# A change to a kernel

A Trainium2 kernel in Tile for eight cores. Each change is traced through the code before it is run; then its result is given, and at the end why.

## The inputs

From the reference program:

~~~python
kernel_name = 'mk_conv_preact_d2_conv_nchw128_7b6f99'
~~~

The reference program's inputs, by name, type and shape, before any split over the cores:

~~~text
x: bfloat16 [16, 128, 64, 64]
L0_conv_w_is: bfloat16 [512, 128]
L0_conv_b_is: bfloat16 [512]
L0_conv_w_ss: bfloat16 [512, 128, 2]
L0_conv_b_ss: bfloat16 [512]
L1_conv_pre_w: bfloat16 [4, 128]
L1_conv_pre_b: bfloat16 [4]
L1_conv_q_weights: bfloat16 [2, 4, 3]
L1_conv_post_w: bfloat16 [128, 4]
L1_conv_post_b: bfloat16 [128]
~~~

## The kernel

This version passes the check below. Lines that stand in the diff are not repeated here, as marked.

~~~python
import math
import ml_dtypes
import numpy as np
import concourse.bass as bass
from concourse import mybir
from concourse.libnrt import PhysicalAddress, get_dma_mask_from_physical, logical_to_physical_core_id
BF = mybir.dt.bfloat16
F32 = mybir.dt.float32
# ... lines 9 to 21 stand in the diff
    return {"x": (("core_a", "core_b", "hbm"), None, None, None)}
def _bit(i, w):
    return (i >> (3 - w)) & 1
def _cnot_perm(r):
    perm = []
    for i in range(16):
        b = [_bit(i, w) for w in range(4)]
        for w in range(4):
            if b[w]:
                b[(w + r) % 4] ^= 1
        perm.append(b[0] * 8 + b[1] * 4 + b[2] * 2 + b[3])
    return perm
def _consts():
    c1, c2 = _cnot_perm(1), _cnot_perm(2)
    inv1 = [0] * 16
    for i, v in enumerate(c1):
        inv1[v] = i
    coef = np.zeros((16, 2, 4, 16), np.float32)
    off = np.zeros((16, 2, 4, 16), np.float32)
    def ry(a, b):
        if a == b:
            return 0.5, math.pi / 2
        return (-0.5, 0.0) if a == 0 else (0.5, 0.0)
    for p in range(16):
        for j in range(16):
            for w in range(4):
                coef[p, 0, w, j], off[p, 0, w, j] = ry(_bit(inv1[p], w), _bit(j, w))
                coef[p, 1, w, j], off[p, 1, w, j] = ry(_bit(j, w), _bit(p, w))
    beta = np.zeros((16, 16, 24), np.float32)
    for p in range(16):
        for j in range(16):
            for w in range(4):
                beta[p, j, 12 + 3 * w] += 0.5 * (2 * _bit(p, w) - 1)
                beta[p, j, 3 * w + 2] += 0.5 * (2 * _bit(inv1[p], w) - 1)
                beta[p, j, 3 * w] += 0.5 * (2 * _bit(j, w) - 1)
    sgn = np.zeros((5, 128), np.float32)
    for k in range(128):
        i = k % 16
        for w in range(4):
            sgn[w, k] = 1 - 2 * _bit(c2[i], w)
        sgn[4, k] = 1.0
    group = np.zeros((128, 128), np.float32)
    for a in range(128):
        group[a, a // 4 * 4:a // 4 * 4 + 4] = 0.25
    mask = np.zeros((128, 8), np.float32)
    for a in range(128):
        mask[a, a // 16] = 1.0
    gm = np.zeros((128, 4), np.float32)
    for a in range(128):
        gm[a, a // 32] = 1.0
    c128 = np.concatenate([group, mask, np.full((128, 1), -0.5, np.float32), gm], 1)
    c16 = np.concatenate([coef.reshape(16, -1) / (2 * math.pi), off.reshape(16, -1) / (2 * math.pi),
                          beta.reshape(16, -1) / (2 * math.pi)], 1).astype(np.float32)
    ind = np.zeros((128, 4, HW), np.float32)
    for r in range(8):
        g = r % 4
        ind[r, SLOTS.index(g)] = 1.0 if g == GATE_G else 0.5
    return c128, c16, sgn, ind.reshape(128, -1), np.concatenate([np.eye(128, dtype=np.float32) * v for v in (1.0, 0.5, 0.25)], 1)
def kernel(tc, ins, outs):
    nc = tc.nc
    out = outs[0]
    c128_np, c16_np, sgn_np, ind_np, eye_np = _consts()
    cst = dict(
        c128=nc.inline_tensor(c128_np, name="c128"), c16=nc.inline_tensor(c16_np, name="c16"),
        sgn=nc.inline_tensor(sgn_np, name="sgn"), ind=nc.inline_tensor(ind_np.astype(ml_dtypes.bfloat16), name="ind"),
        eye=nc.inline_tensor(eye_np.astype(ml_dtypes.bfloat16), name="eye"))
    with tc.sbuf_pool(name="sb", bufs=1) as pool, tc.psum_pool(name="ps", bufs=1) as pp:
        land = [pool.tile([128, 7, NPIX], BF, name=f"land{b}") for b in range(2)]
        with tc.collective(replica_groups=[list(range(8))], shared_outs=[l[:] for l in land], sems=2 * NP) as cc:
            k = _Kernel(tc, nc, ins, pool, pp, cst)
            k.load()
            k.run()
            k.tail(0)
            k.finish_recurrence()
            _send(tc, nc, cc, out, k.xn[0], land[0], 0)
            k.tail(1)
            _send(tc, nc, cc, out, k.xn[1], land[1], 1)
def _send(tc, nc, cc, out, ob, land, b):
    def phys(base, r, node):
        return PhysicalAddress.from_phys(logical_to_physical_core_id(base + r, node), node_id=node)
    flat = [out[i].rearrange("c h w -> c (h w)") for i in range(16)]
    for arm in tc.SwitchCoreId([mybir.EngineType.Pool, mybir.EngineType.SP], n=256):
        r = arm.logical % 8
        base = arm.logical - r
        node = arm.node_id_4
        if r:
            p0 = phys(base, 0, node)
            m = get_dma_mask_from_physical(arm.pa.phys, p0.phys)
            for k in range(NP):
                s = slice(k * PW, (k + 1) * PW)
                cc.remote_dma(land[:, r - 1, s], ob[:, s], remote_sem=cc.sems[b * NP + k],
                              pid=p0.pnc, routing_id=p0.rid, dma_engine_mask=m)
        else:
            if b == 0:
                cc.wait_entry_barrier(synchronizes=[land[:]])
            tot = sum(bin(get_dma_mask_from_physical(phys(base, s, node).phys, arm.pa.phys)).count("1") for s in range(1, 8))
            for k in range(NP):
                s = slice(k * PW, (k + 1) * PW)
                nc.sync.dma_start(out=flat[b][:, s], in_=ob[:, s])
            for k in range(NP):
                s = slice(k * PW, (k + 1) * PW)
                cc.wait_inc(cc.sems[b * NP + k], tot, acquire=[land[:, :, s]])
                for q in range(7):
                    nc.sync.dma_start(out=flat[2 * (q + 1) + b][:, s], in_=land[:, q, s])
def _span(t):
    lo, hi = max(0, t - 63), min(63, t)
# ... lines 128 to 133 stand in the diff
        self.V, self.A, self.G, self.T = nc.vector, nc.scalar, nc.gpsimd, nc.tensor
        sbt = self.sbt
        self.xs = [sbt(f"xs{b}", [128, NPIX], BF) for b in range(2)]
        self.xn = [sbt(f"xn{b}", [128, NPIX], BF) for b in range(2)]
        self.hb = [sbt(f"hb{b}", [128, 66 * PIT], BF) for b in range(2)]
        self.bank = [[pp.tile([128, 512], F32, name=f"bk{b}{k}") for k in range(4)] for b in range(2)]
        self.F = [self.bank[b][0][:, 0:HW] for b in range(2)]
        self.IG = [self.bank[b][1][:, 0:2 * HW].rearrange("p (g r) -> p g r", g=2) for b in range(2)]
        self.O = [self.bank[b][2][:, 0:HW] for b in range(2)]
        self.E = [self.bank[b][3][:, 0:2 * HW].rearrange("p (g r) -> p g r", g=2) for b in range(2)]
        self.tf = [sbt(f"tf{b}", [128, HW]) for b in range(2)]
        self.tig = [sbt(f"tig{b}", [128, 2, HW]) for b in range(2)]
        self.to = [sbt(f"to{b}", [128, HW]) for b in range(2)]
        self.u = [sbt(f"u{b}", [128, HW]) for b in range(2)]
        self.tt = [sbt(f"tt{b}", [128, HW]) for b in range(2)]
        self.th = [sbt(f"th{b}", [128, HW]) for b in range(2)]
        self.st = [sbt(f"st{b}", [128, 16, 6]) for b in range(2)]
        self.st2 = [sbt(f"st2{b}", [128, 17, 6]) for b in range(2)]
        self.mv = [None, None]
    def sbt(self, name, shape, dt=F32):
        return self.pool.tile(shape, dt, name=name)
    def load(self):
        nc, ins, sbt, cst, G, V = self.nc, self.ins, self.sbt, self.cst, self.G, self.V
        x = ins["x"]
        ld = nc.sync.dma_start
        self.A.preload_act_table_set("silu_and_others")
# ... lines 160 to 165 stand in the diff
        self.gmat, self.mask, self.mhalf, self.gm = c128[:, 0:128], c128[:, 128:136], c128[:, 136:137], c128[:, 137:141]
        load_x(0, (3072, 4096))
        eyes = sbt("eye_s", [128, 3, 128], BF)
        ld(out=eyes[:].rearrange("p a b -> p (a b)"), in_=cst["eye"][:])
        self.eye, self.eye2, self.eye4 = (eyes[:, k, :] for k in range(3))
        self.wis_n = sbt("wis_n", [128, 4, 128], BF)
        ld(out=self.wis_n[:], in_=ins["L0_conv_w_is"].rearrange("(g o) i -> o g i", g=4))
        self.brow = sbt("brow", [128, 128], BF)
        V.memset(self.brow[:], 0.0)
        ld(out=self.brow[0:4, :], in_=ins["L0_conv_b_is"].rearrange("(g o) -> g o", g=4))
        ld(out=self.brow[4:8, :], in_=ins["L0_conv_b_ss"].rearrange("(g o) -> g o", g=4))
        self.wss_n = sbt("wss_n", [128, 4, 256], BF)
        ld(out=self.wss_n[:], in_=ins["L0_conv_w_ss"].rearrange("(g o) i k -> o g (i k)", g=4))
        self.ind = sbt("ind_s", [128, 4, HW], BF)
        ld(out=self.ind[:].rearrange("p a b -> p (a b)"), in_=cst["ind"][:])
        load_x(1, (0, 1024, 2048, 3072, 4096))
        for b in range(2):
            V.memset(self.hb[b][:, 0:PIT], 0.0)
            V.memset(self.hb[b][:, 0:65 * PIT].rearrange("p (r w) -> p r w", w=PIT)[:, :, 0:1], 0.0)
            V.memset(self.E[b], 0.0)
        self.ones = sbt("ones", [128, 128], BF)
# ... lines 187 to 205 stand in the diff
    def act_sums(self, b, o, n, acc):
        A = self.A
# ... lines 208 to 231 stand in the diff
    def double_piece(self, b, k):
        s = slice(k * 1024, (k + 1) * 1024)
        self.V.tensor_scalar(out=self.xs[b][:, s], in0=self.xs[b][:, s], scalar1=2.0, scalar2=None, op0=ALU.mult)
    def yadd(self, eng, b, r, n):
        hv = self.hb[b][:, (r + 1) * PIT:(r + n + 1) * PIT].rearrange("p (r w) -> p r w", w=PIT)[:, :, 1:PIT]
# ... lines 237 to 253 stand in the diff
            return
        lo, hi, n = _span(t)
        L = slice(lo, hi + 1)
        left = _dg(self.hb[b], (lo + 1) * PIT + (t - lo), n, PIT - 1)
        above = _dg(self.hb[b], lo * PIT + (t - lo) + 1, n, PIT - 1)
        for g, dst, last in ((GATE_F, self.F[b][:, L], True), (GATE_I, self.IG[b][:, 0, L], False),
                             (GATE_G, self.IG[b][:, 1, L], True), (GATE_O, self.O[b][:, L], True)):
            T.matmul(dst, lhsT=self.wss[:, 0, g, :], rhs=above, start=False, stop=False)
            T.matmul(dst, lhsT=self.wss[:, 1, g, :], rhs=left, start=False, stop=last)
    def gate_f(self, b, t):
        lo, hi, n = _span(t)
        L = slice(lo, hi + 1)
        self.A.activation(out=self.tf[b][:, L], in_=self.F[b][:, L], func=ACTF.Tanh)
    def gate_ig(self, b, t):
        lo, hi, n = _span(t)
        L = slice(lo, hi + 1)
        self.A.activation(out=self.tig[b][:, :, L], in_=self.IG[b][:, :, L], func=ACTF.Tanh)
    def gate_o(self, b, t):
        lo, hi, n = _span(t)
        L = slice(lo, hi + 1)
        self.A.activation(out=self.to[b][:, L], in_=self.O[b][:, L], func=ACTF.Tanh)
    def cell_u(self, b, t):
        lo, hi, n = _span(t)
        L = slice(lo, hi + 1)
        self.V.scalar_tensor_tensor(out=self.u[b][:, L], in0=self.tf[b][:, L], scalar=1.0, in1=self.E[b][:, t % 2, L], op0=ALU.add, op1=ALU.mult)
    def cell_t(self, b, t):
        lo, hi, n = _span(t)
        L = slice(lo, hi + 1)
        self.V.scalar_tensor_tensor(out=self.tt[b][:, L], in0=self.tig[b][:, 0, L], scalar=1.0, in1=self.tig[b][:, 1, L], op0=ALU.add, op1=ALU.mult)
    def cell_e(self, b, t):
        lo, hi, n = _span(t)
        L = slice(lo, hi + 1)
        self.V.scalar_tensor_tensor(out=self.E[b][:, (t + 1) % 2, L], in0=self.u[b][:, L], scalar=0.5, in1=self.tt[b][:, L], op0=ALU.mult, op1=ALU.add)
    def cell_th(self, b, t):
        lo, hi, n = _span(t)
        L = slice(lo, hi + 1)
        self.A.activation(out=self.th[b][:, L], in_=self.E[b][:, (t + 1) % 2, L], func=ACTF.Tanh, scale=0.5)
    def cell_h(self, b, t):
        lo, hi, n = _span(t)
        L = slice(lo, hi + 1)
        hout = _dg(self.hb[b], (lo + 1) * PIT + (t - lo) + 1, n, PIT - 1)
        self.V.scalar_tensor_tensor(out=hout, in0=self.to[b][:, L], scalar=1.0, in1=self.th[b][:, L], op0=ALU.add, op1=ALU.mult)
# ... lines 296 to 303 stand in the diff
            self._weights(0)
            self.mv[0] = self.stats_finish(self.st[0][:, 0:12, :], self.bank[0][3][:, 256:258], "n1_0", 1e-5, acc, 0.75)
# ... lines 306 to 404 stand in the diff
        if part == 0:
            self.wis = sbt("wis", [128, 4, 128], BF)
            self.wss = sbt("wss", [128, 2, 4, 128], BF)
            for g in range(4):
                T.matmul(pt[0][:, g, :], lhsT=self.wis_n[:, g, :], rhs=self.eye if g == GATE_G else self.eye2, start=True, stop=True)
            A.copy(out=self.wis[:], in_=pt[0])
            return
        for k in range(2):
            for g in range(4):
                T.matmul(pt[1 + k][:, g, :], lhsT=self.wss_n[:, g, :].rearrange("p (i k) -> p i k", k=2)[:, :, k],
                         rhs=self.eye2 if g == GATE_G else self.eye4, start=True, stop=True)
            A.copy(out=self.wss[:, k], in_=pt[1 + k])
    def _quantum_steps(self):
        V, A, G, T, sbt = self.V, self.A, self.G, self.T, self.sbt
        c16, bank = self.c16, self.bank
        self.prewT = sbt("prewT", [128, 4])
        self.gpost = sbt("gpost", [128, 4, 128], BF)
        gpS = sbt("gpS", [128, 128])
        self.pb8 = sbt("pb8", [128, 2, 4])
        self.ublk = [sbt(f"ublk{h}", [128, 128], BF) for h in range(2)]
        qw = sbt("qw", [16, 24])
        ang = sbt("ang", [16, 160])
        angk = sbt("angk", [16, 160])
        bt = sbt("bt", [16, 16, 24])
        sn = sbt("sn", [16, 160])
        kk = sbt("kk", [16, 2, 2, 16])
        wk = sbt("wk", [16, 2, 16])
        wrep = sbt("wrep", [16, 2, 8, 16])
        wc = [sbt(f"wc{c}", [16, 16]) for c in range(2)]
# ... lines 434 to 485 stand in the diff
        y = self.xs[b]
        self.yadd(V, b, 63, 1)
        self.stats_piece(self.st2, b, 16, 63 * HW, HW)
        nm, rs = self.stats_finish(self.st2[b][:], B[3][:, 256:258], f"n2_{b}", 4e-5)
        pm = sbt(f"pm{b}", [128, 2, 4])
        prew8 = self.prewT[:].unsqueeze(1).to_broadcast([128, 2, 4])
        V.tensor_scalar(out=pm[:], in0=prew8, scalar1=nm[:], scalar2=None, op0=ALU.mult)
        pwb = sbt(f"pwb{b}", [128, 2, 4], BF)
        V.tensor_scalar(out=pwb[:], in0=prew8, scalar1=rs[:], scalar2=None, op0=ALU.mult)
        nb = sbt(f"nb{b}", [128, 2, 4], BF)
        V.scalar_tensor_tensor(out=nb[:], in0=pm[:], scalar=rs[:], in1=self.pb8[:], op0=ALU.mult, op1=ALU.add)
        qk = sbt(f"qk{b}", [128, 32, 2, 4])
        sc = sbt(f"sc{b}", [128, 32, 2, 4])
        ab = sbt(f"ab{b}", [128, 2, 32, 2, 2])
        s16 = sbt(f"s16_{b}", [128, 32, 4, 4], BF)
        sTs = sbt(f"sTs{b}", [128, 4, 128], BF)
        P = sbt(f"P{b}", [128, 4, 2, 128], BF)
        nbf = nb[:].rearrange("p c w -> p (c w)").unsqueeze(1)
        def angles(bk, lo, hi):
            n = hi - lo
            xq = bk[:, 0:8 * n].rearrange("p (n e) -> p n e", e=8)
            T.matmul(bk[:, 0:8 * n], lhsT=self.eye, rhs=self.zero[:, 0:8 * n], start=True, stop=False)
            for k in range(n):
                T.matmul(xq[:, k], lhsT=y[:, (lo + k) * 128:(lo + k + 1) * 128], rhs=pwb[:], start=False, stop=False)
            T.matmul(xq, lhsT=self.ones[:], rhs=nbf.to_broadcast([128, n, 8]), start=False, stop=True)
            xv = xq.rearrange("p n (c w) -> p n c w", c=2)
            V.tensor_scalar(out=qk[:, lo:hi], in0=xv, scalar1=MAGIC, scalar2=None, op0=ALU.add)
            V.scalar_tensor_tensor(out=qk[:, lo:hi], in0=qk[:, lo:hi], scalar=MAGIC, in1=xv, op0=ALU.subtract, op1=ALU.subtract)
            A.activation(out=sc[:, lo:hi], in_=qk[:, lo:hi], func=ACTF.Sin, scale=-TWO_PI)
        def kron(lo, hi):
            n = hi - lo
            scv = sc[:, lo:hi]
            for e in range(2):
                V.tensor_tensor(out=ab[:, e, lo:hi], in0=scv[:, :, :, 2 * e:2 * e + 1].to_broadcast([128, n, 2, 2]),
                                in1=scv[:, :, :, 2 * e + 1].unsqueeze(2).to_broadcast([128, n, 2, 2]), op=ALU.mult)
        def state(j):
            J = slice(8 * j, 8 * j + 8)
            abv = ab[:, :, J].rearrange("p e n c d -> p e n (c d)")
            V.tensor_tensor(out=s16[:, J], in0=abv[:, 0].unsqueeze(3).to_broadcast([128, 8, 4, 4]),
                            in1=abv[:, 1].unsqueeze(2).to_broadcast([128, 8, 4, 4]), op=ALU.mult)
            sT = B[2][:].bitcast(BF)[:, 0:128]
            T.transpose(sT, s16[:, J].rearrange("p a c d -> p (a c d)"), self.eye)
            A.copy(out=sTs[:, j], in_=sT)
        def prob(j):
            psi = B[1][:, 0:256].rearrange("p (h n) -> p h n", h=2)
            for h in range(2):
                T.matmul(psi[:, h], lhsT=self.ublk[h][:], rhs=sTs[:, j], start=True, stop=True)
            A.activation(out=P[:, j], in_=psi, func=ACTF.Square)
        def post(j):
            s0, s1 = slice(j * 1024, j * 1024 + 512), slice(j * 1024 + 512, j * 1024 + 1024)
            fo0, fo1 = B[3][:], B[0][:]
            for m in range(4):
                T.matmul(fo0[:, m * 128:(m + 1) * 128], lhsT=self.gpost[:, m, :], rhs=P[:, j, 0, :], start=True, stop=True)
            for m in range(4):
                T.matmul(fo1[:, m * 128:(m + 1) * 128], lhsT=self.gpost[:, m, :], rhs=P[:, j, 1, :], start=False, stop=m == 3)
            V.scalar_tensor_tensor(out=self.xn[b][:, s0], in0=y[:, s0], scalar=0.5, in1=fo0, op0=ALU.mult, op1=ALU.add)
            A.copy(out=self.xn[b][:, s1], in_=fo1)
        def post_y(j):
            T.matmul(B[0][:], lhsT=self.eye2, rhs=y[:, j * 1024 + 512:j * 1024 + 1024], start=True, stop=False)
        angles(B[0], 0, 8)
        angles(B[1], 8, 32)
        kron(0, 8)
        state(0)
        post_y(0)
        kron(8, 32)
        prob(0)
        state(1)
        post(0)
        for j in range(1, 4):
            post_y(j)
            prob(j)
            if j < 3:
                state(j + 1)
            post(j)
~~~

## The check

Each version is built for the chip and then run in the instruction-level simulator with its race detector on. The run must end, and the outputs must be finite and agree with the reference within bounds. A version can fail by a data race, a semaphore race, a deadlock, NaN or inf, wrong values, a read of memory that it has not written, or a refusal by the build. The simulator fills memory that was never written with NaN and refuses most reads of bytes that still belong to an earlier tile. Tile gives a tile its slot at its first write; tiles of one tag take their slots in the order in which the code first writes them, while other ready work may be reordered; a deadlock over slots is found when the kernel is built.

## Change 1, to the kernel above

~~~diff
--- before.py
+++ after.py
@@ -9,13 +9,13 @@
 ALU = mybir.AluOpType
 ACTF = mybir.ActivationFunctionType
 MAGIC = 12582912.0
+XB = 2000
 TWO_PI = 6.283185
 HW = 64
 NPIX = HW * HW
 PIT = HW + 1
 NP = 4
 PW = NPIX // NP
-LAG = 8
 GATE_O, GATE_F, GATE_I, GATE_G = 0, 1, 2, 3
 SLOTS = (GATE_F, GATE_I, GATE_G, GATE_O)
 def input_shard_spec():
@@ -128,6 +128,27 @@
     return lo, hi, hi - lo + 1
 def _dg(ap, start, n, step):
     return ap[:, start:start + (n - 1) * step + 1:step]
+class _Sched:
+    def __init__(self, t0, pad):
+        self.busy = {e: [] for e in ("P", "A", "V", "G")}
+        self.ops = []
+        self.t0, self.pad = t0, pad
+    def put(self, eng, ready, dur, fn, pad=None):
+        pad = self.pad if pad is None else pad
+        t = max(ready, self.t0)
+        iv = self.busy[eng]
+        k = 0
+        for k, (a, b) in enumerate(iv):
+            if t + dur + pad <= a:
+                break
+            t = max(t, b)
+        else:
+            k = len(iv)
+        iv.insert(k, (t, t + dur))
+        self.ops.append((t, len(self.ops), fn))
+        return t + dur
+    def order(self):
+        return [(t, fn) for t, _, fn in sorted(self.ops, key=lambda o: o[:2])]
 class _Kernel:
     def __init__(self, tc, nc, ins, pool, pp, cst):
         self.tc, self.nc, self.ins, self.pool, self.pp, self.cst = tc, nc, ins, pool, pp, cst
@@ -160,6 +181,19 @@
         def load_x(b, cuts):
             for lo, hi in zip(cuts, cuts[1:]):
                 ld(out=self.xs[b][:, lo:hi], in_=x[b].rearrange("c h w -> c (h w)")[:, lo:hi])
+        self.qwb = sbt("qwb", [16, 24], BF)
+        G.dma_start(out=self.qwb[:], in_=ins["L1_conv_q_weights"].rearrange("l w c -> (l w c)").partition_broadcast(16))
+        self.c16 = sbt("c16s", [16, 128 + 128 + 384])
+        G.dma_start(out=self.c16[:], in_=cst["c16"][:])
+        self.prew = sbt("prew", [4, 128], BF)
+        G.dma_start(out=self.prew[:], in_=ins["L1_conv_pre_w"][:, :])
+        self.preb = sbt("preb", [128, 4], BF)
+        G.dma_start(out=self.preb[:], in_=ins["L1_conv_pre_b"][:].partition_broadcast(128))
+        self.postn = sbt("postn", [128, 5], BF)
+        G.dma_start(out=self.postn[:, 0:4], in_=ins["L1_conv_post_w"][:, :])
+        G.dma_start(out=self.postn[:, 4:5], in_=ins["L1_conv_post_b"].rearrange("(o a) -> o a", a=1))
+        self.sgn = sbt("sgn_s", [5, 128])
+        G.dma_start(out=self.sgn[:], in_=cst["sgn"][:])
         load_x(0, (0, 512, 1024, 2048, 3072))
         c128 = sbt("c128s", [128, 141])
         ld(out=c128[:], in_=cst["c128"][:])
@@ -187,19 +221,6 @@
         G.memset(self.ones[:], 1.0)
         self.zero = sbt("zero", [128, 192], BF)
         G.memset(self.zero[:], 0.0)
-        self.qwb = sbt("qwb", [16, 24], BF)
-        ld(out=self.qwb[:], in_=ins["L1_conv_q_weights"].rearrange("l w c -> (l w c)").partition_broadcast(16))
-        self.c16 = sbt("c16s", [16, 128 + 128 + 384])
-        ld(out=self.c16[:], in_=cst["c16"][:])
-        self.prew = sbt("prew", [4, 128], BF)
-        ld(out=self.prew[:], in_=ins["L1_conv_pre_w"][:, :])
-        self.preb = sbt("preb", [128, 4], BF)
-        ld(out=self.preb[:], in_=ins["L1_conv_pre_b"][:].partition_broadcast(128))
-        self.postn = sbt("postn", [128, 5], BF)
-        ld(out=self.postn[:, 0:4], in_=ins["L1_conv_post_w"][:, :])
-        ld(out=self.postn[:, 4:5], in_=ins["L1_conv_post_b"].rearrange("(o a) -> o a", a=1))
-        self.sgn = sbt("sgn_s", [5, 128])
-        ld(out=self.sgn[:], in_=cst["sgn"][:])
     def stats_piece(self, st, b, k, o=None, n=256):
         o = k * 256 if o is None else o
         self.V.bn_stats(out=st[b][:, k, :], in_=self.xs[b][:, o:o + n])
@@ -208,24 +229,33 @@
         junk = self.sbt(f"junk{b}_{o}", [128, n], BF)
         for k, (f, sc) in enumerate(((ACTF.Identity, 1.0 / (NPIX - n)), (ACTF.Square, (NPIX - n) ** -0.5))):
             A.activation(out=junk[:], in_=self.xs[b][:, o:o + n], func=f, scale=sc, accum_out=acc[:, k:k + 1])
-    def stats_finish(self, st, ps, name, eps, acc=None, frac=1.0):
+    def stats_stages(self, st, ps, name, eps, acc=None, frac=1.0):
         V, T, sbt = self.V, self.T, self.sbt
-        mv = sbt(name + "_mv", [128, 2])
-        V.bn_aggr(out=mv[:], in_=st)
-        V.scalar_tensor_tensor(out=mv[:, 1:2], in0=mv[:, 0:1], scalar=mv[:, 0:1], in1=mv[:, 1:2], op0=ALU.mult, op1=ALU.add)
-        if acc is not None:
-            T.matmul(ps, lhsT=self.gmat, rhs=acc[:], start=True, stop=False)
-        T.matmul(ps, lhsT=self.gmat, rhs=mv[:], start=acc is None, stop=True)
-        n2 = sbt(name + "_n2", [128, 1])
-        ee = sbt(name + "_ee", [128, 1])
-        nm = sbt(name + "_nmean", [128, 1])
-        V.tensor_scalar(out=n2[:], in0=ps[:, 0:1], scalar1=-frac * frac, scalar2=None, op0=ALU.mult)
-        V.tensor_scalar(out=ee[:], in0=ps[:, 1:2], scalar1=frac, scalar2=eps, op0=ALU.mult, op1=ALU.add)
-        V.scalar_tensor_tensor(out=ee[:], in0=n2[:], scalar=ps[:, 0:1], in1=ee[:], op0=ALU.mult, op1=ALU.add)
-        rs = sbt(name + "_rstd", [128, 1])
-        self.G.tensor_tensor(out=rs[:], in0=ee[:], in1=self.mhalf, op=ALU.pow)
-        V.tensor_scalar(out=nm[:], in0=ps[:, 0:1], scalar1=-frac, scalar2=None, op0=ALU.mult)
-        return nm, rs
+        mv, n2, ee = sbt(name + "_mv", [128, 2]), sbt(name + "_n2", [128, 1]), sbt(name + "_ee", [128, 1])
+        nm, rs = sbt(name + "_nmean", [128, 1]), sbt(name + "_rstd", [128, 1])
+        def mm():
+            if acc is not None:
+                T.matmul(ps, lhsT=self.gmat, rhs=acc[:], start=True, stop=False)
+            T.matmul(ps, lhsT=self.gmat, rhs=mv[:], start=acc is None, stop=True)
+        def moments():
+            V.tensor_scalar(out=n2[:], in0=ps[:, 0:1], scalar1=-frac * frac, scalar2=None, op0=ALU.mult)
+            V.tensor_scalar(out=ee[:], in0=ps[:, 1:2], scalar1=frac, scalar2=eps, op0=ALU.mult, op1=ALU.add)
+        return (nm, rs), [
+            ("V", 175, 127, lambda: V.bn_aggr(out=mv[:], in_=st)),
+            ("V", 130, 149, lambda: V.scalar_tensor_tensor(out=mv[:, 1:2], in0=mv[:, 0:1], scalar=mv[:, 0:1],
+                                                           in1=mv[:, 1:2], op0=ALU.mult, op1=ALU.add)),
+            ("P", 426, 197, mm),
+            ("V", 130, 127, moments),
+            ("V", 130, 150, lambda: V.scalar_tensor_tensor(out=ee[:], in0=n2[:], scalar=ps[:, 0:1], in1=ee[:],
+                                                           op0=ALU.mult, op1=ALU.add)),
+            ("G", 505, 80, lambda: self.G.tensor_tensor(out=rs[:], in0=ee[:], in1=self.mhalf, op=ALU.pow)),
+            ("V", 65, 127, lambda: V.tensor_scalar(out=nm[:], in0=ps[:, 0:1], scalar1=-frac, scalar2=None, op0=ALU.mult)),
+        ]
+    def stats_finish(self, *a, **k):
+        mv, stages = self.stats_stages(*a, **k)
+        for st in stages:
+            st[3]()
+        return mv
     def norm(self, b, lo, hi):
         nm, rs = self.mv[b]
         self.V.tensor_scalar(out=self.xn[b][:, lo:hi], in0=self.xs[b][:, lo:hi], scalar1=nm[:], scalar2=rs[:], op0=ALU.add, op1=ALU.mult)
@@ -237,17 +267,24 @@
         xv = self.xs[b][:, r * HW:(r + n) * HW].rearrange("p (r w) -> p r w", w=HW)
         eng.tensor_tensor(out=xv, in0=xv, in1=hv, op=ALU.add)
     def pre(self, b, t):
+        for part in "fgo":
+            self.pre_part(b, t, part)
+    def pre_part(self, b, t, part):
         T = self.T
         lo, hi, n = _span(t)
         L = slice(lo, hi + 1)
         xd = _dg(self.xn[b], t + 63 * lo, n, 63)
-        T.matmul(self.F[b][:, L], lhsT=self.brow[:], rhs=self.ind[:, 0, 0:n], start=True, stop=False)
-        T.matmul(self.F[b][:, L], lhsT=self.wis[:, GATE_F, :], rhs=xd, start=False, stop=t == 0)
-        T.matmul(self.IG[b][:, :, L], lhsT=self.brow[:], rhs=self.ind[:, 1:3, 0:n], start=True, stop=False)
-        T.matmul(self.IG[b][:, 0, L], lhsT=self.wis[:, GATE_I, :], rhs=xd, start=False, stop=False)
-        T.matmul(self.IG[b][:, 1, L], lhsT=self.wis[:, GATE_G, :], rhs=xd, start=False, stop=t == 0)
-        T.matmul(self.O[b][:, L], lhsT=self.brow[:], rhs=self.ind[:, 3, 0:n], start=True, stop=False)
-        T.matmul(self.O[b][:, L], lhsT=self.wis[:, GATE_O, :], rhs=xd, start=False, stop=t == 0)
+        last = t == 0
+        if part == "f":
+            T.matmul(self.F[b][:, L], lhsT=self.brow[:], rhs=self.ind[:, 0, 0:n], start=True, stop=False)
+            T.matmul(self.F[b][:, L], lhsT=self.wis[:, GATE_F, :], rhs=xd, start=False, stop=last)
+        elif part == "g":
+            T.matmul(self.IG[b][:, :, L], lhsT=self.brow[:], rhs=self.ind[:, 1:3, 0:n], start=True, stop=False)
+            T.matmul(self.IG[b][:, 0, L], lhsT=self.wis[:, GATE_I, :], rhs=xd, start=False, stop=False)
+            T.matmul(self.IG[b][:, 1, L], lhsT=self.wis[:, GATE_G, :], rhs=xd, start=False, stop=last)
+        else:
+            T.matmul(self.O[b][:, L], lhsT=self.brow[:], rhs=self.ind[:, 3, 0:n], start=True, stop=False)
+            T.matmul(self.O[b][:, L], lhsT=self.wis[:, GATE_O, :], rhs=xd, start=False, stop=last)
     def crit(self, b, t):
         T = self.T
         if t == 0:
@@ -296,8 +333,10 @@
     def run(self):
         tc, V, A, G, T, sbt = self.tc, self.V, self.A, self.G, self.T, self.sbt
         ET = mybir.EngineType
-        with tc.manual_schedule(engines={ET.PE, ET.Activation, ET.DVE}):
+        with tc.manual_schedule(engines={ET.PE, ET.Activation, ET.DVE, ET.Pool}):
+            self._plan()
             acc = sbt("acc", [128, 2])
+            self.q_head()
             self.act_sums(0, 1024, 1024, acc)
             for k, o in enumerate((0, 1, 2, 3, 8, 9, 10, 11, 12, 13, 14, 15)):
                 self.stats_piece(self.st, 0, k, o * 256)
@@ -306,99 +345,95 @@
             self._weights(1)
             self.norm(0, 0, 128)
             self.pre(0, 0)
-            after_h = {t: [] for t in range(127)}
-            mid = {t: [] for t in range(127)}
-            after_h[0].append(lambda: self.norm(0, 128, 1024))
-            for k in range(1, 4):
-                after_h[k].append(lambda k=k: self.norm(0, k * 1024, (k + 1) * 1024))
-            k = 0
-            for t in range(1, 8):
-                dst = [mid[t]] + ([after_h[t]] if t < 4 else [after_h[t]] * 2)
-                for d in dst:
-                    if k < 16:
-                        d.append(lambda k=k: self.stats_piece(self.st, 1, k))
-                        k += 1
-            assert k == 16
-            def fin():
-                self.mv[1] = self.stats_finish(self.st[1][:, 0:16, :], self.bank[1][3][:, 256:258], "n1_1", 1e-5)
-                self.norm(1, 0, 256)
-            after_h[7].append(fin)
-            after_h[9].append(lambda: self.norm(1, 256, 1024))
-            for k in range(1, 4):
-                after_h[9 + k].append(lambda k=k: self.norm(1, k * 1024, (k + 1) * 1024))
+            for t, fn in self.plan:
+                if t < self.a_end:
+                    fn()
+    def _plan(self):
+        V, A, G = self.V, self.A, self.G
+        S = _Sched(0, 15)
+        MM = 0.513
+        def step(b, t, c, pad):
+            n = _span(t)[2]
+            m = max(26, MM * n)
+            act, act2, dve = (61 + n) / 1.2, (61 + 2 * n) / 1.2, (66 + n) / 0.96
+            if t:
+                e = S.put("P", max(c["h"] + 149, c["pre"]), 8 * m, lambda: self.crit(b, t), pad)
+            else:
+                e = c["pre"]
+            s = e - 8 * m
+            f = S.put("A", s + m + MM * n + 197, act, lambda: self.gate_f(b, t), pad)
+            g = S.put("A", max(f, s + 5 * m + MM * n + 197), act2, lambda: self.gate_ig(b, t), pad)
+            o = S.put("A", max(g, s + 7 * m + MM * n + 197), act, lambda: self.gate_o(b, t), pad)
+            u = S.put("V", max(f + 152, c["e"] + 127), dve, lambda: self.cell_u(b, t), pad)
+            x = S.put("V", max(u, g + 152), dve, lambda: self.cell_t(b, t), pad)
+            ee = S.put("V", max(u, x) + 127, dve, lambda: self.cell_e(b, t), pad)
+            th = S.put("A", ee + 135, act, lambda: self.cell_th(b, t), pad)
+            h = S.put("V", max(th, o) + 152, dve, lambda: self.cell_h(b, t), pad)
+            p = 0
+            if t < 126:
+                n = _span(t + 1)[2]
+                m = max(26, MM * n)
+                p = S.put("P", f + 174, 2 * m, lambda: self.pre_part(b, t + 1, "f"), pad)
+                p = S.put("P", max(p, g + 174), 2 * m + max(26, 2 * MM * n), lambda: self.pre_part(b, t + 1, "g"), pad)
+                p = S.put("P", max(p, o + 174), 2 * m, lambda: self.pre_part(b, t + 1, "o"), pad)
+            return {"h": h, "e": ee, "pre": p}
+        def chain(stages, t):
+            for eng, dur, lat, fn in stages:
+                t = S.put(eng, t, dur, fn) + lat
+            return t
+        c = {"h": 0, "e": 0, "pre": 200}
+        hA = []
+        for t in range(127):
+            c = step(0, t, c, 0)
+            hA.append(c["h"])
+        self.a_end = hA[126] - 1
+        S.put("V", 0, 420, lambda: self.norm(0, 128, 1024))
+        for k in range(1, 4):
+            S.put("V", 500 * k, 460, lambda k=k: self.norm(0, k * 1024, (k + 1) * 1024))
+        for k in range(15):
+            t = S.put("G", hA[66 + 4 * k] + 150, 623, lambda k=k: self.yadd(G, 0, 4 * k, 4))
+            S.put("V", t + 120, 335, lambda k=k: self.stats_piece(self.st2, 0, k))
+        t = S.put("V", hA[125] + 127, 170, lambda: self.yadd(V, 0, 60, 3))
+        S.put("V", t + 127, 269, lambda: self.stats_piece(self.st2, 0, 15, 60 * HW, 3 * HW))
+        q = self._quantum_steps()
+        t = 0
+        for eng, dur, lat, fn in q:
+            t = S.put(eng, t, dur, fn) + lat
+        t = 0
+        for k in range(16):
+            t = S.put("V", XB + (k // 4) * 800, 335, lambda k=k: self.stats_piece(self.st, 1, k))
+        self.mv[1], stages = self.stats_stages(self.st[1][:, 0:16, :], self.bank[1][3][:, 256:258], "n1_1", 1e-5)
+        t = chain(stages, t + 127)
+        t = S.put("V", t, 180, lambda: self.norm(1, 0, 128)) + 150
+        c = {"h": 0, "e": 0, "pre": S.put("P", t, 210, lambda: self.pre(1, 0))}
+        tn = S.put("V", t, 420, lambda: self.norm(1, 128, 1024))
+        for k in range(1, 4):
+            tn = S.put("V", tn + 400, 460, lambda k=k: self.norm(1, k * 1024, (k + 1) * 1024))
+        hB = []
+        for t in range(127):
+            c = step(1, t, c, 15)
+            hB.append(c["h"])
+        for b in range(2):
             for k in range(4):
-                mid[14 + k].append(lambda k=k: self.double_piece(0, k))
-                mid[18 + k].append(lambda k=k: self.double_piece(1, k))
-            q = self._quantum_steps()
-            for k, f in enumerate(q):
-                mid[1 + k].append(f)
-            for k in range(15):
-                mid[66 + 4 * k + 2].append(lambda k=k: self.stats_piece(self.st2, 0, k))
-                t1 = 66 + 4 * k + LAG + 2
-                if t1 < 127:
-                    mid[t1].append(lambda k=k: self.stats_piece(self.st2, 1, k))
-                    self.b_rows = k + 1
-            mid[126].append(lambda: self.stats_piece(self.st2, 0, 15, 60 * HW, 3 * HW))
-            for t in range(127):
-                s = t - LAG
-                self.crit(0, t)
-                if s >= 0:
-                    self.pre(1, s)
-                    self.crit(1, s)
-                self.gate_f(0, t)
-                self.gate_ig(0, t)
-                self.gate_o(0, t)
-                if t < 126:
-                    self.pre(0, t + 1)
-                self.cell_u(0, t)
-                self.cell_t(0, t)
-                self.cell_e(0, t)
-                if s >= 0:
-                    self.gate_f(1, s)
-                    self.gate_ig(1, s)
-                self.cell_th(0, t)
-                if s >= 0:
-                    self.gate_o(1, s)
-                    self.cell_u(1, s)
-                    self.cell_t(1, s)
-                if s < 0:
-                    for f in mid[t]:
-                        f()
-                self.cell_h(0, t)
-                if s < 0:
-                    for f in after_h[t]:
-                        f()
-                else:
-                    self.cell_e(1, s)
-                    for f in mid[t] + after_h[t]:
-                        f()
-                    self.cell_th(1, s)
-                    self.cell_h(1, s)
-                if t >= 66 and (t - 66) % 4 == 0 and t < 126:
-                    self.yadd(G, 0, t - 66, 4)
-                if t == 125:
-                    self.yadd(G, 0, 60, 3)
-                if s >= 66 and (s - 66) % 4 == 0 and (s - 66) // 4 < self.b_rows:
-                    self.yadd(G, 1, s - 66, 4)
+                S.put("V", 30000 + 3000 * k, 400, lambda b=b, k=k: self.double_piece(b, k))
+        for k in range(15):
+            if hB[66 + 4 * k] + 1500 > self.a_end:
+                break
+            t = S.put("G", hB[66 + 4 * k] + 150, 623, lambda k=k: self.yadd(G, 1, 4 * k, 4))
+            S.put("V", t + 120, 335, lambda k=k: self.stats_piece(self.st2, 1, k))
+            self.b_rows = k + 1
+        self.hB = hB
+        self.plan = S.order()
     def finish_recurrence(self):
-        for s in range(127 - LAG, 127):
-            self.pre(1, s)
-            self.crit(1, s)
-            self.gate_f(1, s)
-            self.gate_ig(1, s)
-            self.gate_o(1, s)
-            self.cell_u(1, s)
-            self.cell_t(1, s)
-            self.cell_e(1, s)
-            self.cell_th(1, s)
-            self.cell_h(1, s)
-            while self.b_rows < 15 and 66 + 4 * self.b_rows <= s:
-                self.yadd(self.V, 1, 4 * self.b_rows, 4)
-                self.stats_piece(self.st2, 1, self.b_rows)
-                self.b_rows += 1
-            if s == 125:
-                self.yadd(self.V, 1, 60, 3)
-                self.stats_piece(self.st2, 1, 15, 60 * HW, 3 * HW)
+        for t, fn in self.plan:
+            if t >= self.a_end:
+                fn()
+                while self.b_rows < 15 and self.hB[66 + 4 * self.b_rows] <= t:
+                    self.yadd(self.V, 1, 4 * self.b_rows, 4)
+                    self.stats_piece(self.st2, 1, self.b_rows)
+                    self.b_rows += 1
+        self.yadd(self.V, 1, 60, 3)
+        self.stats_piece(self.st2, 1, 15, 60 * HW, 3 * HW)
     def _weights(self, part):
         A, T, sbt = self.A, self.T, self.sbt
         pt = [self.bank[1][k][:].rearrange("p (g o) -> p g o", g=4) for k in range(3)]
@@ -434,52 +469,61 @@
         up = bank[1][0][:, 0:32].rearrange("p (c i) -> p c i", c=2)
         upS = sbt("upS", [128, 2, 16])
         postT = sbt("postT", [5, 128])
-        def s0():
+        t8 = ang[:, 0:128].rearrange("p (a j) -> p a j", j=16)
+        theta = qw[:].rearrange("p (a c) -> p a c", c=3)[:, :, 1:2].to_broadcast([16, 8, 16])
+        misc = bank[1][1][:].bitcast(BF)
+        gp = bank[1][2][:, 0:128]
+        sv = sn[:, 0:128].rearrange("p (l w j) -> p l w j", l=2, w=4)
+        def g0():
             G.tensor_copy(out=qw[:], in_=self.qwb[:])
-            t8 = ang[:, 0:128].rearrange("p (a j) -> p a j", j=16)
-            theta = qw[:].rearrange("p (a c) -> p a c", c=3)[:, :, 1:2].to_broadcast([16, 8, 16])
             G.tensor_tensor(out=t8, in0=theta, in1=c16[:, 0:128].rearrange("p (a j) -> p a j", j=16), op=ALU.mult)
             G.tensor_tensor(out=ang[:, 0:128], in0=ang[:, 0:128], in1=c16[:, 128:256], op=ALU.add)
             G.tensor_tensor(out=bt[:], in0=qw[:].unsqueeze(1).to_broadcast([16, 16, 24]),
                             in1=c16[:, 256:640].rearrange("p (j k) -> p j k", k=24), op=ALU.mult)
-            misc = bank[1][1][:].bitcast(BF)
+        def p0():
             T.transpose(misc[0:5, 0:128], self.postn[:], self.eye)
+            T.transpose(misc[:, 128:132], self.prew[:], self.eye[0:4, 0:4])
+        def a0():
             A.copy(out=postT[:], in_=misc[0:5, 0:128])
-            T.transpose(misc[:, 128:132], self.prew[:], self.eye[0:4, 0:4])
             A.mul(out=self.prewT[:], in_=misc[:, 128:132], mul=0.25)
-        def s1():
-            gp = bank[1][2][:, 0:128]
+        def p1():
             T.matmul(gp, lhsT=self.sgn[:], rhs=postT[:], start=True, stop=True)
+        def a1():
             A.copy(out=gpS[:], in_=gp)
-            G.tensor_tensor(out=self.gpost[:], in0=gpS[:].unsqueeze(1).to_broadcast([128, 4, 128]),
-                            in1=self.gm.unsqueeze(2).to_broadcast([128, 4, 128]), op=ALU.mult)
-            G.tensor_scalar(out=self.pb8[:, 1, :], in0=self.preb[:], scalar1=1.0 / 512, scalar2=None, op0=ALU.mult)
-            G.tensor_scalar(out=self.pb8[:, 0, :], in0=self.pb8[:, 1, :], scalar1=0.25 / 128, scalar2=None, op0=ALU.add)
+        def v1():
             V.tensor_reduce(out=ang[:, 128:144], in_=bt[:], axis=mybir.AxisListType.X, op=ALU.add)
+        def g1():
             G.tensor_scalar(out=ang[:, 144:160], in0=ang[:, 128:144], scalar1=0.25, scalar2=None, op0=ALU.add)
             G.tensor_scalar(out=angk[:], in0=ang[:], scalar1=MAGIC, scalar2=None, op0=ALU.add)
             G.tensor_scalar(out=angk[:], in0=angk[:], scalar1=MAGIC, scalar2=None, op0=ALU.subtract)
             G.tensor_tensor(out=ang[:], in0=ang[:], in1=angk[:], op=ALU.subtract)
-        def s2():
+        def a2():
             A.activation(out=sn[:], in_=ang[:], func=ACTF.Sin, scale=TWO_PI)
-            sv = sn[:, 0:128].rearrange("p (l w j) -> p l w j", l=2, w=4)
+        def g2():
             G.tensor_tensor(out=kk[:], in0=sv[:, :, 0:2, :], in1=sv[:, :, 2:4, :], op=ALU.mult)
             G.tensor_tensor(out=wk[:], in0=kk[:, :, 0, :], in1=kk[:, :, 1, :], op=ALU.mult)
             for c, o in ((0, 144), (1, 128)):
                 G.tensor_tensor(out=wc[c][:], in0=wk[:, 0, :], in1=sn[:, o:o + 16], op=ALU.mult)
                 G.tensor_copy(out=wrep[:, c], in_=wc[c][:].unsqueeze(1).to_broadcast([16, 8, 16]))
-        def s3():
+        def p3():
             for c in range(2):
                 T.matmul(up[:, c, :], lhsT=wrep[:, c].rearrange("p a j -> p (a j)"), rhs=wk[:, 1, :], start=True, stop=True)
+        def a3():
             A.copy(out=upS[:], in_=up)
+        def g3():
             for h in range(2):
                 for c in range(2):
                     G.tensor_tensor(out=self.ublk[h][:].rearrange("p (m c i) -> p m c i", m=4, c=2)[:, :, c, :],
                                     in0=upS[:, c, :].unsqueeze(1).to_broadcast([128, 4, 16]),
                                     in1=self.mask[:, 4 * h:4 * h + 4].unsqueeze(2).to_broadcast([128, 4, 16]), op=ALU.mult)
-        def nop():
-            pass
-        return [s0, s1, nop, s2, nop, s3]
+            G.tensor_tensor(out=self.gpost[:], in0=gpS[:].unsqueeze(1).to_broadcast([128, 4, 128]),
+                            in1=self.gm.unsqueeze(2).to_broadcast([128, 4, 128]), op=ALU.mult)
+            G.tensor_scalar(out=self.pb8[:, 1, :], in0=self.preb[:], scalar1=1.0 / 512, scalar2=None, op0=ALU.mult)
+            G.tensor_scalar(out=self.pb8[:, 0, :], in0=self.pb8[:, 1, :], scalar1=0.25 / 128, scalar2=None, op0=ALU.add)
+        self.q_head = g0
+        return [("P", 110, 197, p0), ("A", 210, 180, a0), ("P", 430, 197, p1), ("A", 160, 160, a1), ("V", 480, 150, v1),
+                ("G", 1900, 200, g1), ("A", 230, 200, a2), ("G", 1700, 200, g2), ("P", 500, 200, p3), ("A", 100, 200, a3),
+                ("G", 3500, 100, g3)]
     def tail(self, b):
         V, A, T, sbt = self.V, self.A, self.T, self.sbt
         B = self.bank[b]
~~~

### Trace

**Step 1. The diff, hunk by hunk.**
- Constants: `XB = 2000` is added and `LAG` goes.
- `_Sched` is new: interval lists for "P", "A", "V", "G", first fit, sorted by start time.
- Loads of `qwb`, `c16`, `prew`, `preb`, `postn`, `sgn` move earlier, from `ld` to `G.dma_start`.
- `stats_finish` becomes stages plus a runner.
- `pre` is split into parts f, g, o.
- `run` adds Pool to the manual engines; `_plan` replaces the hand interleaving of chains b=0 and b=1.
- `finish_recurrence` runs plan entries from `a_end` on.
- `_quantum_steps` is split by engine over `bank[1][0..2]`.

**Step 2. Moved loads.** The destination names, shapes and sources are unchanged. None casts: the BF tiles take the same inputs as before and the two F32 tiles take the F32 constants. The Trainium skill allows plain DMAs from the GpSimd queue. Each first reader (`g0`, `p0`, `p1`, `g1`) is issued in `run`, after `load`.

**Step 3. New names.** `self.q_head = g0` is set inside `_quantum_steps`, which `_plan` calls before `self.q_head()`. `self.mv[1]` is set in `_plan`, and `norm` reads it only when its lambda runs. `self.wis` and `self.wss` are read inside `pre_part` and `crit`, which run after `_weights`. `_plan` itself issues no instruction. `stats_finish(...)` in `tail` passes st, ps, name, eps by position and unpacks `(nm, rs)`, which still fits.

**Step 4. `_Sched.put`.** With an empty list the `else` gives k = 0. Otherwise the first gap with `t + dur + pad <= a` is taken, and t never falls below the previous end. Operations are traced by start time, so a dependency holds if the producer's start is before the consumer's. Tile supplies semaphores from the traced order. The danger is therefore an edge that the plan does not model.

**Step 5. Chain b=0.** At t=0, `pre` = 200 and m = 26, so s = -8. Gate f runs about 215–267, g 320–372, o 372–424, u 419–489, x 524–594, e 721–791, th 926–978, h 1130–1200. Step 1 starts its crit at 1349. `pre_part(…"f")` starts at f + 174, after the gate has read F; g and o are alike. Crit waits for both `c["h"] + 149` and `c["pre"]`. The period is about 1350 + 6.14n.

**Step 6. Is `norm(0,128,1024)` traced before `pre(0,2)`, which reads pixel 128?** It needs 435 ns on V; the first such gap is at about 1200. `pre_part(0,2,"f")` starts at about 1798. It is in time. The other three norms take the gaps after h of steps 1, 2, 3, while pixel 1024 is read for t=16.

**Step 7. Do the quantum steps clash with chain b=1 in `bank[1]`?** p0 starts at 0, a0 at 424, p1 at 814, a1 near 1790. v1 (480) misses the gaps used by norms and goes to about 6685. g1 then runs from 7315 to 9215, g2 ends near 11600, and p3 and a3 end before about 13000. The stats pieces of b=1 need 350 ns each. The gap after h (about 580) holds one; the gap between e and h (287 + (61+n)/1.2) holds one only from n = 15. Piece 15 ends near 25100. The stats matmul lands near 26050, `norm(1,0,128)` near 28130, `pre(1,0)` near 28490. a3 has read `up` long before, so the shared banks are free.

**Step 8. Is `norm(1,128,1024)` before `pre(1,2)`?** Its ready time is 28463; the first gap with 435 ns opens near 29612. B's h for t=0 is pushed behind it to about 30030, and `pre(1,2)` belongs to the step after that. It is in time. The following norms go to about 31097, 32588 and 34085, well ahead of t=15.

**Step 9. Doubling.** `double_piece` carries no modelled dependency, only 30000 + 3000k. For b=1 it must follow the norm of the same pixels: 29612 against 30000, 31097 against 33000, 32588 against 36000, 34085 against 39000. The first margin is only about 390 ns. If that norm slipped by one gap, the doubling would need 415 ns from 30000, but the gap ends near 30216, so it would slip too. The order holds.

**Step 10. Can a doubling slip past `yadd`, which would double h as well?** Doublings are placed after both chains, and B's operations fragment V. With B locked beside A, the gap after h often holds B's u, x, e or h, leaving under 415. By hand: around n = 30–33 B starts at about 1150 into A's step and u, x, e fill the gap. At n = 33 B's e no longer fits, moves between A's x and e, its h falls in the inner gap, and B's crit misses A's next crit on P. The gap after A's step n = 34 (about 625 ns) then holds no B operation. The same turn comes again near n = 38 and about every fourth step. The four b=0 doublings thus land near n = 34, 38, 42, 46, about 48 to 70 us. The first `yadd(G,0,0,4)` is at `hA[66]`, above 100 us. The b=1 doublings follow near n = 50 to 62, ahead of `hB[66]`, which falls later still. The estimate is by hand, so some risk remains.

**Step 11. Tail of chain 0.** Row group 4k ends on diagonal 66+4k, and `yadd` starts at `hA[66 + 4 * k] + 150`, after that h. The last pair starts at `hA[125] + 127`, and its `stats_piece` fits in the inner gap of step 126, before `a_end = hA[126] - 1`. So `tail(0)` finds pieces 0–15 of `st2[0]` traced; piece 16 is its own.

**Step 12. Tail of chain 1.** B loses about one step in four, so near `a_end` it is around t = 80. `hB[66] + 1500` is then below `a_end`, and `b_rows` is set at least once. In `finish_recurrence` the `while` uses `self.hB[66 + 4 * self.b_rows] <= t`, so each h precedes its `yadd`. The last entries lie past `hB[122]`, so rows reach 15; then come rows 60–62, and `tail` adds row 63.

**Step 13. Operands and order.** The Pool operations touch SBUF only; `gp` and `up` are copied by ACT first. p0 puts two transposes into disjoint columns of one bank; the Trainium skill says clearing written-bits leaves data, so the first survives. In-order engines following one trace order cannot form a cycle, and each tile has its own name.

**Step 14. Weighing.** No definite fault is found. The riskiest new access is `double_piece` on `xs`, ordered only by planned time; it is closed by the 30000 + 3000k ready times on one side and the empty gaps well before `hA[66]` on the other. The forecast is a pass; if it fails, wrong values are likeliest.

Verdict before the run: it passes the check (chance of passing: 77 in 100).

### Result

The version passed the check.

## Why change 1 passed

A near version read memory that it had not written, or went out of bounds:

~~~text
concourse.bass_interp.WorkerFailure: Worker process crashed during simulation: 1 (exit code 1), 2 (exit code 1), 3 (exit code 1), 4 (exit code 1), 5 (exit code 1), 6 (exit code 1), 7 (exit code 1), 8 (exit code 1)
Worker 1 raised RuntimeError: Attempt to read data for sbuf tensor st20_133 (id: 28) accessed memory that's partially uninitialized
(The other workers' errors are in this exception's `raised`, and on stderr.)
~~~

From that version to this one:

~~~diff
--- before.py
+++ after.py
@@ -394,5 +394,6 @@
             t = S.put("G", hA[66 + 4 * k] + 150, 623, lambda k=k: self.yadd(G, 0, 4 * k, 4))
             S.put("V", t + 120, 335, lambda k=k: self.stats_piece(self.st2, 0, k))
-        t = S.put("G", hA[125] + 150, 503, lambda: self.yadd(G, 0, 60, 3))
+        t = S.put("V", hA[125] + 127, 170, lambda: self.yadd(V, 0, 60, 3))
+        S.put("V", t + 127, 269, lambda: self.stats_piece(self.st2, 0, 15, 60 * HW, 3 * HW))
         q = self._quantum_steps()
         t = 0
~~~

The easiest break was the completeness of `st2[0]`. `tail(0)` calls `stats_finish(self.st2[b][:], ...)`, which reads all 17 slots. The loop `for k in range(15)` in `_plan` fills 0 to 14 and `tail` itself fills 16. The change removes the old `mid[126]` append that filled slot 15, so only `S.put("V", t + 127, 269, lambda: self.stats_piece(self.st2, 0, 15, 60 * HW, 3 * HW))` fills it now.

Its start must also fall before `a_end`, or `tail(0)` is traced first. Counted from `hA[125]`, `yadd` runs 127–297; the piece is ready at 424, fits neither before `cell_u` (576) nor in the short gaps, and starts near 948. The end of recurrence 0 is near 1356, so `t < self.a_end` holds.

The near version has the `yadd` on "G" and no piece 15. Its message names `st20_133`, and the only tile that the code names `st20` is `st2[0]`, through `f"st2{b}"`, as "partially uninitialized": one of 17 slots is missing. The deciding rule, that a read such as this `bn_aggr` needs every byte it covers written, comes from the stated check and the message; which slot is missing comes from the code.

On a chip. No chip run of this version is shown, and a pass in the simulator leaves that open.

The trace in hindsight. The forecast was right. Step 11 decided it: it places the last pair before `a_end` and accounts for pieces 0–15 plus 16; recounted, the piece starts about 948 after `hA[125]`, against about 1355 for `a_end`. One detail is false: step 2 lists `g1` as the first reader of a moved load, but `g1` reads only `ang` and `angk`, and `preb` is first read in `g3`. `g3` is also traced in `run`, after `load`, so the conclusion of step 2 stands. The times in steps 5 to 9 recount to within a few tens of nanoseconds. Step 10's places for the doublings and step 12's "around t = 80" were estimates, not derivations; the pass settles that no doubling came late enough to spoil the values and that `b_rows` had a value.

To carry over. When a hand schedule replaces listed calls, count the writers of every slot that a later whole-tile read covers, and check that the last writer's planned start lies before the cut after which that read is issued.
